# A change to a kernel

A Trainium2 kernel in Tile. Each change is traced through the code before it is run; then its result is given, and at the end why.

## The inputs

From the reference program:

~~~python
kernel_name = 'mk_prb_d2_jaxref_r4_730af6'
~~~

The reference program's inputs, by name, type and shape:

~~~text
L0_attn_x: float32 [1, 4096, 256]
L0_attn_W_q: float32 [256, 256]
L0_attn_W_k: float32 [256, 256]
L0_attn_W_v: float32 [256, 256]
L0_attn_W_g: float32 [256, 256]
L0_attn_W_o: float32 [256, 256]
L0_attn_log_decay: float32 [256]
L0_ffn_expert_sel: float32 [16, 256]
L0_ffn_keys: float32 [16, 256, 128]
L0_ffn_values: float32 [16, 128, 256]
L1_attn_Wg: float32 [4, 256, 256]
L1_attn_bg: float32 [4, 256]
L1_attn_Wv: float32 [4, 256, 256]
L1_attn_bv: float32 [4, 256]
L1_attn_Wd: float32 [4, 256, 256]
L1_attn_bd: float32 [4, 256]
L1_attn_gate_W: float32 [256, 4]
L1_ffn_gate_w: float32 [8, 256]
L1_ffn_gate_b: float32 [8]
L1_ffn_expert_bias: float32 [8]
L1_ffn_w1: float32 [8, 256, 1024]
L1_ffn_b1: float32 [8, 1024]
L1_ffn_w2: float32 [8, 1024, 256]
L1_ffn_b2: float32 [8, 256]
~~~

## The kernel

This version passes the check below.

~~~python
from contextlib import ExitStack
from itertools import cycle, repeat
import numpy as np
import concourse.bass as bass
import concourse.tile as tile
from concourse import mybir
from concourse._compat import with_exitstack
from concourse.masks import make_identity, make_upper_triangular
F32 = mybir.dt.float32
I32 = mybir.dt.int32
AF = mybir.ActivationFunctionType
ALU = mybir.AluOpType
AX = mybir.AxisListType
P = 128
T, D = 4096, 256
DC = D // P
CHUNK = 32
TB = 512
NB = T // TB
HB = TB // 2
NT = TB // P
NTT = T // P
E0, H0 = 16, 128
EG = 4
SG = 2
SEVEN = 7
M = 4
E1, FF = 8, 1024
FC = FF // P
SL = 256
SN = SL // P
NF = (T + E1 * (P - 1)) // SL
MF = (T - E1 * P) // SL
NS = NF + E1
NG = M + E1
EPS = 1e-5
RG = T + P
PADS = E1 * RG
PE, SP, ACT, DVE, POOL = (getattr(mybir.EngineType, k) for k in ("PE", "SP", "Activation", "DVE", "Pool"))
@with_exitstack
def tile_two_layers(
    ctx: ExitStack,
    tc: tile.TileContext,
    x: bass.AP,
    w_qkgvo: bass.AP,
    log_decay: bass.AP,
    e_sel: bass.AP,
    e_keys: bass.AP,
    e_vals: bass.AP,
    w_scan: bass.AP,
    b_scan: bass.AP,
    w_gate: bass.AP,
    gate_b: bass.AP,
    expert_bias: bass.AP,
    w1: bass.AP,
    b1: bass.AP,
    w2: bass.AP,
    b2: bass.AP,
    out: bass.AP,
):
    nc = tc.nc
    const = ctx.enter_context(tc.tile_pool(name="const", bufs=1, side="left"))
    dram = ctx.enter_context(tc.tile_pool(name="dram", bufs=1, space=bass.MemoryType.DRAM))
    res = ctx.enter_context(tc.tile_pool(name="res", bufs=1, side="left"))
    small = ctx.enter_context(tc.tile_pool(name="small", bufs=2, side="left"))
    ident = const.tile([P, P], F32, name="ident")
    make_identity(nc, ident)
    before = const.tile([P, P], F32, name="before")
    make_upper_triangular(nc, before, val=1.0, diag=False)
    ones = const.tile([P, P], F32, name="ones")
    nc.gpsimd.memset(ones, 1.0)
    xs = {}
    def load_x(b):
        xs[b] = res.tile([P, NT, D], F32, name=f"x_{b}", tag="x", bufs=5)
        nc.sync.dma_start(out=xs[b], in_=x[b * TB : (b + 1) * TB, :].rearrange("(n p) d -> p n d", p=P))
    load_x(0)
    dec = const.tile([P, 1], F32, name="dec")
    nc.sync.dma_start(out=dec, in_=log_decay[0:1, 0:1].broadcast_to([P, 1]))
    nc.scalar.activation(dec, dec, AF.Sigmoid)
    step = const.tile([P, P], F32, name="step")
    nc.vector.tensor_scalar(step, ones, dec, None, ALU.mult)
    nc.vector.memset(step.rearrange("p (g c) -> p g c", c=CHUNK)[:, :, 0:1], 0.0)
    mask = const.tile([P, P], F32, name="mask")
    nc.vector.tensor_tensor_scan(mask, step, ident, 0.0, ALU.mult, ALU.add)
    last = res.tile([P, M, DC], F32, name="last")
    iota = const.tile([P, NF], I32, name="iota")
    nc.gpsimd.iota(iota, pattern=[[1, NF]], base=0, channel_multiplier=0)
    count = const.tile([P, NF], F32, name="count")
    nc.vector.tensor_copy(count, iota)
    rank = const.tile([P, E1], F32, name="rank")
    nc.vector.tensor_scalar(rank, count[:, :E1], -1.0, float(E1), ALU.mult, ALU.add)
    ids = const.tile([P, NTT], I32, name="ids")
    nc.gpsimd.iota(ids, pattern=[[P, NTT]], base=0, channel_multiplier=1)
    region = const.tile([P, E1], F32, name="region")
    nc.vector.tensor_scalar(region, count[:, :E1], float(RG), None, ALU.mult)
    run = const.tile([P, E1], F32, name="run")
    nc.vector.tensor_copy(run, region)
    keep = const.tile([P, E1, NT], F32, name="keep")
    nc.vector.memset(keep, 1.0)
    nc.vector.memset(keep[:, :, 0:1], 0.0)
    pad = const.tile([P, D + 1], F32, name="pad")
    nc.gpsimd.memset(pad, 0.0)
    nc.gpsimd.memset(pad[:, D : D + 1].bitcast(I32), T)
    sel_d = [dram.tile([E0, TB], F32, name=f"sel_d_{b}") for b in range(NB)]
    comb_d = [dram.tile([M, TB], F32, name=f"comb_d_{b}") for b in range(NB)]
    xs_d = dram.tile([PADS + SL, D + 1], F32, name="xs_d")
    base_d = dram.tile([T + 1, D], F32, name="base_d")
    def inverse_root(y, var):
        v = small.tile([P, NT], F32, name="v_eps")
        nc.vector.tensor_scalar(v, var, EPS, None, ALU.add)
        bits = small.tile([P, NT], I32, name="bits")
        nc.vector.tensor_scalar(bits, v.bitcast(I32), 1, None, ALU.logical_shift_right)
        nc.vector.tensor_scalar(y.bitcast(I32), bits, -1.0, float(0x5F3759DF), ALU.mult, ALU.add)
        s = small.tile([P, NT], F32, name="newton")
        for _ in range(4):
            nc.vector.scalar_tensor_tensor(s, y, -0.5, y, ALU.mult, ALU.mult)
            nc.vector.tensor_mul(s, s, v)
            nc.vector.scalar_tensor_tensor(y, s, 1.5, y, ALU.add, ALU.mult)
    def layernorm(xt, xn, mv, rstd):
        st = small.tile([P, NT, nc.vector.BN_STATS_DIM], F32, name="st")
        for n in range(NT):
            nc.vector.bn_stats(st[:, n, :], xt[:, n, :])
            nc.vector.bn_aggr(mv[:, n, :], st[:, n, :])
            if n == NT // 2 - 1:
                yield
        inverse_root(rstd, mv[:, :, 1])
        yield
        for n in range(NT):
            nc.vector.tensor_scalar(
                xn[:, n, :D], xt[:, n, :], mv[:, n, 0:1], rstd[:, n : n + 1], ALU.subtract, ALU.mult
            )
    def transposed(ps, banks, dst, src):
        for c in range(DC):
            pt = ps.tile([P, TB], F32, name="pt", tag=next(banks))
            for n in range(NT):
                nc.tensor.transpose(pt[:, n * P : (n + 1) * P], src[:, n, c * P : (c + 1) * P], ident)
            nc.scalar.copy(dst[:, c, :], pt)
            yield
    def first_max(wk, lg, nt, k, name):
        top = wk.tile([P, nt], F32, name=f"top_{name}")
        nc.vector.tensor_reduce(top, lg, AX.X, ALU.max)
        oh = wk.tile([P, nt, k], F32, name=f"oh_{name}")
        nc.vector.tensor_tensor(oh, lg, top.unsqueeze(2).broadcast_to([P, nt, k]), ALU.is_equal)
        nc.vector.tensor_tensor(oh, oh, rank[:, E1 - k :].unsqueeze(1).broadcast_to([P, nt, k]), ALU.mult)
        lead = wk.tile([P, nt], F32, name=f"lead_{name}")
        nc.vector.tensor_reduce(lead, oh, AX.X, ALU.max)
        nc.vector.tensor_tensor(oh, oh, lead.unsqueeze(2).broadcast_to([P, nt, k]), ALU.is_equal)
        return top, oh
    bs = const.tile([P, 3, M, DC], F32, name="bs")
    scan_only = ctx.enter_context(ExitStack())
    sums_only = ctx.enter_context(ExitStack())
    psc1 = ctx.enter_context(tc.tile_pool(name="ps_scan", bufs=1, space=bass.MemoryType.PSUM))
    xn1T = {}
    def blocks(pool, src, name, tag, eng, bufs=2):
        w = pool.tile([P, SG, SEVEN, P], F32, name=name, tag=tag, bufs=bufs)
        for k in range(2):
            for q in range(SG):
                eng.dma_start(out=w[:, q, 2 * k : 2 * k + 2, :], in_=src[k][:, q])
        return w
    def weight_sums(w, eng):
        a11, a12, a21, a22, s4, s2, s3 = (w[:, :, k, :] for k in range(SEVEN))
        eng.tensor_sub(s3, a11, a21)
        eng.tensor_add(a21, a21, a22)
        eng.tensor_sub(s2, a21, a11)
        eng.tensor_sub(s4, a12, s2)
    def column_sums(pool, xT, name, bufs):
        t = pool.tile([P, 4, HB], F32, name=name, tag="sums", bufs=bufs)
        b11, b12, b21, b22 = (xT[:, c, h * HB : (h + 1) * HB] for c in range(DC) for h in range(2))
        nc.gpsimd.tensor_sub(t[:, 0, :], b12, b11)
        nc.gpsimd.tensor_sub(t[:, 1, :], b22, t[:, 0, :])
        nc.gpsimd.tensor_sub(t[:, 2, :], b22, b12)
        nc.gpsimd.tensor_sub(t[:, 3, :], b21, t[:, 1, :])
        return b11, b21, b22, t[:, 3, :], t[:, 0, :], t[:, 1, :], t[:, 2, :]
    def seven(name, w, cols, z, bank, keep):
        def product(k, to, start):
            at = (0, 1, 4, 3, 2, 5, 6)[k - 1]
            for q in range(SG):
                nc.tensor.matmul(
                    to[:, q, :], w[:, q, at, :], cols[k - 1], start=start and q == 0, stop=True,
                    skip_group_check=True,
                )
        px, py = bank(f"px_{name}"), bank(f"py_{name}")
        product(1, px, True)
        product(2, py, True)
        u1 = keep(f"u1_{name}")
        nc.scalar.copy(u1, px)
        nc.vector.tensor_add(z[0][:, :, :HB], py, u1)
        yield
        product(6, px, False)
        pv = bank(f"pv_{name}")
        product(7, pv, True)
        u2 = keep(f"u2_{name}")
        nc.scalar.copy(u2, px)
        yield
        product(5, px, False)
        u4 = keep(f"u4_{name}")
        nc.scalar.copy(u4, px)
        nc.vector.tensor_add(z[1][:, :, HB:], pv, u4)
        yield
        product(3, px, False)
        product(4, pv, False)
        yield px
        nc.vector.tensor_add(z[1][:, :, :HB], pv, u2)
        yield
    PAIRS = [p for m in range(0, M, 2) for p in (((2, m), (2, m + 1)), ((0, m), (1, m)), ((0, m + 1), (1, m + 1)))]
    CHUNKS = 4
    UNITS = len(PAIRS) * CHUNKS
    wsum_d = [dram.tile([P, SG, SEVEN, P], F32, name=f"wsum_d_{s}") for s in range(len(PAIRS))]
    wraw_d = [dram.tile([P, SG, 4, P], F32, name=f"wraw_d_{s}") for s in range(len(PAIRS))]
    scan_w, cols1, pieces = {}, {}, []
    FIRST_PLAIN = (NB - 2) * len(PAIRS) + len(PAIRS) // 2
    def pair(s):
        (i, m), (j, n) = PAIRS[s]
        w = w_scan[:, i : j + 1, m] if m == n else w_scan[:, i, m : n + 1]
        return [w[:, :, :, ec * P : (ec + 1) * P] for ec in range(DC)]
    def scan_weights(i):
        if i in scan_w or i >= NB * len(PAIRS):
            return
        s = i % len(PAIRS)
        if i >= FIRST_PLAIN:
            scan_w[i] = sk.tile([P, SG, 4, P], F32, name=f"wr_{i}", tag="wset", bufs=2)
            nc.sync.dma_start(out=scan_w[i], in_=wraw_d[s])
        else:
            scan_w[i] = sk.tile([P, SG, SEVEN, P], F32, name=f"ws_{i}", tag="wset", bufs=2)
            nc.sync.dma_start(out=scan_w[i], in_=wsum_d[s])
    def scan_sums():
        with tc.tile_pool(name="stage", bufs=1, side="left") as stage:
            w = {}
            for s in range(len(PAIRS) + 2):
                if s < len(PAIRS):
                    w[s] = blocks(stage, pair(s), f"wst_{s}", f"wst_{s}", nc.sync, 1)
                if 0 <= s - 1 < len(PAIRS):
                    nc.sync.dma_start(out=wraw_d[s - 1], in_=w[s - 1][:, :, :4, :])
                if s >= 2:
                    weight_sums(w[s - 2], nc.gpsimd)
                    nc.gpsimd.dma_start(out=wsum_d[s - 2], in_=w[s - 2])
                yield
    def activate(z, src, s, ec, lo, hi):
        for q, (i, m) in enumerate(PAIRS[s]):
            nc.scalar.activation(
                z[ec][:, q, lo:hi], src[:, q, :], AF.Tanh if i == 1 else AF.Sigmoid, bias=bs[:, i, m, ec : ec + 1]
            )
    banks = cycle(("px", "py", "pv"))
    def bank_of(i, name):
        return name if i % 2 or name == "pv" else {"px": "py", "py": "px"}[name]
    def plain(i, z, b, s):
        w = scan_w[i]
        for ec in range(DC):
            for q, (k, m) in enumerate(PAIRS[s]):
                p = psc1.tile([P, TB], F32, name=f"p_{i}_{ec}_{q}", tag=next(banks))
                for c in range(DC):
                    nc.tensor.matmul(
                        p, w[:, q, 2 * ec + c, :], xn1T[b][:, c, :], start=(c == 0), stop=(c == DC - 1)
                    )
                nc.scalar.activation(
                    z[ec][:, q, :], p, AF.Tanh if k == 1 else AF.Sigmoid, bias=bs[:, k, m, ec : ec + 1]
                )
                yield
    def scans(b):
        acc = sk.tile([P, DC, TB], F32, name=f"acc1_{b}", tag="acc1", bufs=2)
        sums[b] = acc
        decays = None
        def decay(z, ec):
            nc.vector.tensor_scalar(z[ec], z[ec], 0.998, 0.001, ALU.mult, ALU.add)
        def gate(z, ec, alone):
            (nc.gpsimd if alone else nc.vector).tensor_mul(z[ec][:, 1, :], z[ec][:, 0, :], z[ec][:, 1, :])
        def scan(z, a, m, ec):
            h = z[ec][:, 1, :]
            state = last[:, m, ec : ec + 1]
            nc.vector.tensor_tensor_scan(h, a[ec][:, m % 2, :], h, 0.0 if b == 0 else state, ALU.mult, ALU.add)
            if b + 1 < NB:
                nc.gpsimd.tensor_copy(state, h[:, TB - 1 : TB])
        def weigh(z, m, ec):
            w, h = z[ec][:, 0, :], z[ec][:, 1, :]
            if m == 0:
                nc.vector.tensor_mul(acc[:, ec, :], h, cb[m])
            else:
                nc.vector.tensor_mul(w, h, cb[m])
                nc.vector.tensor_add(acc[:, ec, :], acc[:, ec, :], w)
        def follow(z, s):
            nonlocal decays
            if PAIRS[s][0][0] == 2:
                decays = z
                pieces.extend(lambda z=z, ec=ec: decay(z, ec) for ec in range(DC))
                return
            m, alone, a = PAIRS[s][0][1], b * len(PAIRS) + s >= FIRST_PLAIN, decays
            for ec in range(DC):
                pieces.append(lambda ec=ec: gate(z, ec, alone))
            for ec in range(DC):
                pieces.append(lambda ec=ec: scan(z, a, m, ec))
                pieces.append(lambda ec=ec: weigh(z, m, ec))
            if s + 1 == len(PAIRS):
                pieces.append(lambda: finished.append(scans_out(b)))
        cb = {}
        for s in range(len(PAIRS)):
            i = b * len(PAIRS) + s
            scan_weights(i)
            scan_weights(i + 1)
            is_decay = PAIRS[s][0][0] == 2
            z = [
                sk.tile([P, SG, TB], F32, name=f"z_{i}_{ec}", tag="za" if is_decay else "zg", bufs=4)
                for ec in range(DC)
            ]
            if is_decay:
                for _, m in PAIRS[s]:
                    cb[m] = sk.tile([P, TB], F32, name=f"cb_{b}_{m}", tag="cb", bufs=4)
                    nc.sync.dma_start(out=cb[m], in_=comb_d[b][m : m + 1, :].broadcast_to([P, TB]))
            if i >= FIRST_PLAIN:
                for _ in plain(i, z, b, s):
                    while late:
                        late.pop()()
                    yield
                follow(z, s)
            else:
                it = seven(
                    f"s{i}", scan_w[i], cols1[b], z,
                    lambda n, i=i: psc1.tile([P, SG, HB], F32, name=n, tag=bank_of(i, n[:2])),
                    lambda n: su.tile([P, SG, HB], F32, name=n, tag="u", bufs=4),
                )
                next(it)
                while late:
                    late.pop()()
                yield
                next(it)
                activate(z, z[0][:, :, :HB], s, 0, 0, HB)
                yield
                next(it)
                yield
                px = next(it)
                activate(z, px, s, 0, HB, TB)
                next(it)
                rest_of(it)
                if s + 1 == len(PAIRS):
                    cols1.pop(b)
                def end(z=z, s=s):
                    activate(z, z[1], s, 1, 0, TB)
                    follow(z, s)
                late.append(end)
                yield
            scan_w.pop(i)
    late = []
    finished = []
    sums = {}
    def scans_out(b):
        acc = sums.pop(b)
        for k in range(NT // 2):
            if k:
                yield
            pt = psc1.tile([P, 2, D], F32, name=f"pt1_{b}_{k}", tag=bank_of(steps_done // CHUNKS, "py"))
            for i in range(2):
                for ec in range(DC):
                    n = 2 * k + i
                    nc.tensor.transpose(
                        pt[:, i, ec * P : (ec + 1) * P], acc[:, ec, n * P : (n + 1) * P], ident
                    )
            nc.vector.tensor_add(xs[b][:, 2 * k : 2 * k + 2, :], xs[b][:, 2 * k : 2 * k + 2, :], pt)
        nc.gpsimd.dma_start(out=base_d[b * TB : (b + 1) * TB, :].rearrange("(n p) d -> p n d", p=P), in_=xs[b])
        yield 0
    def all_scans():
        for b in range(NB):
            yield from scans(b)
    HALF = (1, 2, 2, 1, 1, 2, 2, 1)
    SCANS_AT = [(0,) * E0, (0,) * len(HALF) + HALF] + [HALF + HALF] * (NB - 2)
    scan_steps = all_scans()
    steps_done = 0
    def scan_step(k=1):
        nonlocal steps_done
        for _ in range(k):
            if finished and steps_done % CHUNKS == 2 and next(finished[0], 0) == 0:
                finished.pop(0)
            due = pieces[:3]
            del pieces[:3]
            next(scan_steps)
            steps_done += 1
            for piece in due:
                piece()
    def rest_of(it):
        for _ in it:
            pass
    filled, written = [], []
    def apart(dma, others, reason):
        for other in others:
            tc.declare_no_dep(dma.ins, other.ins, reason=reason)
        others.append(dma)
    ctx.enter_context(tc.manual_schedule(engines={PE, SP, ACT, DVE}))
    with ExitStack() as l0:
        wp = l0.enter_context(tc.tile_pool(name="w0", bufs=1, side="right"))
        wk = l0.enter_context(tc.tile_pool(name="work0", bufs=1, side="right"))
        ps = l0.enter_context(tc.tile_pool(name="ps0", bufs=1, space=bass.MemoryType.PSUM))
        pacc = l0.enter_context(tc.tile_pool(name="pacc", bufs=2, space=bass.MemoryType.PSUM))
        third = cycle(("b", "c", "a"))
        spare = repeat("c")
        es = wp.tile([P, DC, E0], F32, name="es")
        nc.sync.dma_start(out=es, in_=e_sel)
        def load_w(i, pool, **kw):
            w = pool.tile([P, DC, D], F32, name=f"w5_{i}", **kw)
            nc.sync.dma_start(out=w, in_=w_qkgvo[i])
            return w
        wq, wkk = (load_w(i, wk, tag="selb", bufs=3) for i in (0, 1))
        wg, wv, wo = (load_w(i, wp) for i in (2, 3, 4))
        load_x(1)
        keys, vals, ksum_d = {}, {}, []
        def key_sums(i):
            g = i % (E0 // EG)
            if i in keys or i >= NB * (E0 // EG):
                return
            if i < E0 // EG:
                group = e_keys[:, g * EG : (g + 1) * EG].rearrange("p (q i) c h -> p q i c h", i=2)
                keys[i] = blocks(wp, [group[:, :, k] for k in range(2)], f"keys_{i}", "keys", nc.sync)
                ksum_d.append(dram.tile([P, SG, SEVEN, H0], F32, name=f"ksum_d_{g}"))
                if i > 1:
                    first_sums(i)
            else:
                keys[i] = wp.tile([P, SG, SEVEN, H0], F32, name=f"keys_{i}", tag="keys", bufs=2)
                nc.sync.dma_start(out=keys[i], in_=ksum_d[g])
        def first_sums(i):
            weight_sums(keys[i], nc.gpsimd if i else nc.vector)
            nc.gpsimd.dma_start(out=ksum_d[i], in_=keys[i])
        def values(i):
            g = i % (E0 // EG)
            if i in vals or i >= NB * (E0 // EG):
                return
            vals[i] = wp.tile([P, EG, D], F32, name=f"vals_{i}", tag="vals", bufs=2)
            nc.sync.dma_start(out=vals[i], in_=e_vals[:, g * EG : (g + 1) * EG])
        for i in range(2):
            key_sums(i)
            values(i)
        gate_w_sb = const.tile([P, DC, NG], F32, name="gate_w_sb")
        nc.sync.dma_start(out=gate_w_sb, in_=w_gate)
        gbias = const.tile([P, 2, E1], F32, name="gbias")
        nc.sync.dma_start(out=gbias[:, 0, :], in_=gate_b.broadcast_to([P, E1]))
        nc.sync.dma_start(out=gbias[:, 1, :], in_=expert_bias.broadcast_to([P, E1]))
        def load_late():
            nc.gpsimd.dma_start(out=bs, in_=b_scan)
            for n in range(SN):
                nc.gpsimd.dma_start(out=xs_d[PADS + n * P : PADS + (n + 1) * P, :], in_=pad)
            nc.gpsimd.dma_start(out=base_d[T : T + 1, :], in_=pad[0:1, :D])
        wqk = wp.tile([P, DC, D], F32, name="wqk")
        def fold():
            raw = []
            for j, w in enumerate((wq, wkk)):
                r = wk.tile([P, DC, D], F32, name=f"raw_{j}", tag=f"proj{j}")
                pt = ps.tile([P, DC, D], F32, name=f"ptw_{j}", tag=next(third))
                for ec in range(DC):
                    for c in range(DC):
                        nc.tensor.transpose(
                            pt[:, ec, c * P : (c + 1) * P], w[:, c, ec * P : (ec + 1) * P], ident
                        )
                nc.vector.tensor_copy(r, pt)
                raw.append(r)
            pw = ps.tile([P, DC, D], F32, name="pw", tag=next(third))
            for c in range(DC):
                for ec in range(DC):
                    nc.tensor.matmul(
                        pw[:, c, :], raw[0][:, ec, c * P : (c + 1) * P], raw[1][:, ec, :],
                        start=(ec == 0), stop=(ec == DC - 1),
                    )
            nc.vector.tensor_copy(wqk, pw)
        def norm0(b, out):
            xn = wk.tile([P, NT, D], F32, name=f"xn_{b}", tag="xn")
            mv = small.tile([P, NT, 2], F32, name="mv")
            rstd = small.tile([P, NT], F32, name="rstd")
            yield from layernorm(xs[b], xn, mv, rstd)
            yield
            xnT = wk.tile([P, DC, TB], F32, name=f"xnT_{b}", tag="xnT", bufs=2)
            yield from transposed(ps, third if b == 0 else spare, xnT, xn)
            for n in range(NT):
                nc.gpsimd.tensor_add(xs[b][:, n, :], xs[b][:, n, :], xn[:, n, :])
            psel = ps.tile([P, TB], F32, name=f"psel_{b}", tag=next(third if b == 0 else spare))
            for c in range(DC):
                nc.tensor.matmul(psel[:E0, :], es[:, c, :], xnT[:, c, :], start=(c == 0), stop=(c == DC - 1))
            sel = wk.tile([E0, TB], F32, name=f"sel_{b}", tag="sel", bufs=1)
            nc.scalar.activation(sel, psel[:E0, :], AF.Sigmoid)
            nc.sync.dma_start(out=sel_d[b], in_=sel)
            out[b] = xnT
            yield
        def attention0(b, xnT):
            proj = []
            banks = cycle(("b", "c", "a"))
            for i, w in enumerate((wqk, wg)):
                t = wk.tile([P, DC, TB], F32, name=f"proj{i}_{b}", tag=f"proj{i}")
                for ec in range(DC):
                    pp = ps.tile([P, TB], F32, name=f"pp{i}_{b}_{ec}", tag=next(banks))
                    for c in range(DC):
                        nc.tensor.matmul(
                            pp, w[:, c, ec * P : (ec + 1) * P], xnT[:, c, :], start=(c == 0), stop=(c == DC - 1)
                        )
                    if i == 1:
                        nc.scalar.activation(t[:, ec, :], pp, AF.Sigmoid)
                    else:
                        nc.scalar.copy(t[:, ec, :], pp)
                proj.append(t)
            yT, gT = proj
            pst = ps.tile([P, NT, P], F32, name=f"pst_{b}", tag=next(banks))
            for n in range(NT):
                for c in range(DC):
                    nc.tensor.matmul(
                        pst[:, n, :], xnT[:, c, n * P : (n + 1) * P], yT[:, c, n * P : (n + 1) * P],
                        start=(c == 0), stop=(c == DC - 1),
                    )
            sT = wk.tile([P, NT, P], F32, name=f"sT_{b}", tag="sT")
            nc.vector.tensor_tensor(sT, pst, mask.unsqueeze(1).broadcast_to([P, NT, P]), ALU.mult)
            v = wk.tile([P, NT, D], F32, name=f"v_{b}", tag="proj0")
            for h in range(NT // 2):
                pv = ps.tile([P, 2, D], F32, name=f"pv_{b}_{h}", tag=next(banks))
                for k in range(2):
                    n = 2 * h + k
                    for c in range(DC):
                        nc.tensor.matmul(
                            pv[:, k, :], xnT[:, c, n * P : (n + 1) * P], wv[:, c, :],
                            start=(c == 0), stop=(c == DC - 1),
                        )
                nc.scalar.copy(v[:, 2 * h : 2 * h + 2, :], pv)
            yield
            for ec in range(DC):
                po = ps.tile([P, TB], F32, name=f"po_{b}_{ec}", tag="bc"[ec])
                for n in range(NT):
                    nc.tensor.matmul(
                        po[:, n * P : (n + 1) * P], v[:, n, ec * P : (ec + 1) * P], sT[:, n, :], start=True, stop=True
                    )
                nc.vector.tensor_tensor(gT[:, ec, :], po, gT[:, ec, :], ALU.mult)
            yield gT
        def selection(b, g):
            sb = []
            for i in range(2):
                t = wk.tile([P, SG, TB], F32, name=f"selb_{b}_{g}_{i}", tag="selb", bufs=3)
                nc.sync.dma_start(
                    out=t,
                    in_=sel_d[b][g * EG : (g + 1) * EG, :]
                    .rearrange("(q i) t -> i q t", i=2)[i].partition_broadcast(P),
                )
                sb.append(t)
            return sb
        NB_G = E0 // EG
        def experts0(b, cols, selb0, att, beside):
            acc = [pacc.tile([P, 2, D], F32, name=f"acc_{b}_{h}", tag="acc") for h in range(NT // 2)]
            rs = {}
            def scores(g):
                selb = selb0 if g == 0 else selection(b, g)
                r = [wk.tile([P, SG, TB], F32, name=f"rs_{b}_{g}_{i}", tag="rs", bufs=3) for i in range(2)]
                rs[g] = r
                def selected(i, src, lo, hi):
                    nc.vector.scalar_tensor_tensor(
                        r[i][:, :, lo:hi], src, 0.0, selb[i][:, :, lo:hi], ALU.max, ALU.mult
                    )
                it = seven(
                    f"{b}_{g}", keys.pop(NB_G * b + g), cols, r,
                    lambda n: ps.tile([P, SG, HB], F32, name=n, tag={"px": "a", "py": "c", "pv": "b"}[n[:2]]),
                    lambda n: wk.tile([P, SG, HB], F32, name=n, tag=n[:2]),
                )
                next(it)
                key_sums(NB_G * b + g + 1)
                yield
                next(it)
                yield
                next(it)
                selected(0, r[0][:, :, :HB], 0, HB)
                yield
                px = next(it)
                selected(0, px, HB, TB)
                next(it)
                selected(1, r[1], 0, TB)
                rest_of(it)
                yield
            def into(n, lhsT, rhs, first, stop):
                nc.tensor.matmul(
                    acc[n // 2][:, n % 2, :], lhsT, rhs, start=first and n % 2 == 0, stop=stop, skip_group_check=True
                )
            def gated(n):
                for c in range(DC):
                    into(n, og[:, c, n * P : (n + 1) * P], wo[:, c, :], c == 0, False)
            ahead = scores(0)
            next(ahead)
            og = next(att)
            next(ahead)
            gated(0)
            next(ahead)
            gated(1)
            gated(2)
            gated(3)
            next(ahead)
            k = 0
            for g in range(E0 // EG):
                ahead = scores(g + 1) if g + 1 < E0 // EG else iter(())
                r = rs.pop(g)
                values(NB_G * b + g + 1)
                val = vals.pop(NB_G * b + g)
                for i in range(2):
                    for q in range(SG):
                        next(ahead, None)
                        for n in range(NT):
                            into(
                                n, r[i][:, q, n * P : (n + 1) * P], val[:, SG * q + i, :], False, k == E0 - 1
                            )
                        for step in beside.get(k, ()):
                            step()
                        k += 1
            for h in range(NT // 2):
                at = xs[b][:, 2 * h : 2 * h + 2, :]
                nc.vector.tensor_add(at, at, acc[h])
        def norm1(b):
            xn = wk.tile([P, NT, D + 1], F32, name=f"xn1_{b}", tag="xn1")
            mv = small.tile([P, NT, 2], F32, name="mv")
            rstd = small.tile([P, NT], F32, name="rstd")
            rest_of(layernorm(xs[b], xn, mv, rstd))
            nc.gpsimd.tensor_copy(xn[:, :, D : D + 1].bitcast(I32), ids[:, b * NT : (b + 1) * NT].unsqueeze(2))
            yield
            xn1T[b] = sk.tile([P, DC, TB], F32, name=f"xn1T_{b}", tag="xn1T", bufs=2)
            side = spare if b + 1 < NB else third
            yield from transposed(ps, side, xn1T[b], xn)
            if b * len(PAIRS) < FIRST_PLAIN:
                cols1[b] = column_sums(su, xn1T[b], f"sums1_{b}", 2)
            pl = ps.tile([P, NT, NG], F32, name=f"pl_{b}", tag=next(side))
            for n in range(NT):
                for c in range(DC):
                    nc.tensor.matmul(
                        pl[:, n, :], xn1T[b][:, c, n * P : (n + 1) * P], gate_w_sb[:, c, :],
                        start=(c == 0), stop=(c == DC - 1),
                    )
            lg = small.tile([P, NT, NG], F32, name="lg")
            nc.vector.tensor_copy(lg, pl)
            for k in range(2):
                nc.vector.tensor_tensor(
                    lg[:, :, M:], lg[:, :, M:], gbias[:, k, :].unsqueeze(1).broadcast_to([P, NT, E1]), ALU.add
                )
            v1, oh1 = first_max(small, lg[:, :, :M], NT, M, "m1")
            rest = small.tile([P, NT, M], F32, name="rest")
            nc.vector.scalar_tensor_tensor(rest, oh1, -3.0e38, lg[:, :, :M], ALU.mult, ALU.add)
            yield
            v2, oh2 = first_max(small, rest, NT, M, "m2")
            ex = small.tile([P, NT], F32, name="ex")
            nc.vector.tensor_sub(ex, v2, v1)
            yield
            den = small.tile([P, NT], F32, name="den")
            nc.scalar.activation(den, ex, AF.Sigmoid, scale=-1.0)
            nc.scalar.activation(ex, ex, AF.Sigmoid)
            comb = small.tile([P, M, NT], F32, name="comb")
            comb_v = comb.rearrange("p m n -> p n m")
            nc.vector.tensor_tensor(comb_v, oh1, den.unsqueeze(2).broadcast_to([P, NT, M]), ALU.mult)
            nc.vector.tensor_tensor(oh2, oh2, ex.unsqueeze(2).broadcast_to([P, NT, M]), ALU.mult)
            nc.vector.tensor_add(comb_v, comb_v, oh2)
            _, oh = first_max(small, lg[:, :, M:], NT, E1, "e")
            yield
            pct = ps.tile([P, P + 2 * NT * E1], F32, name=f"pct_{b}", tag=next(side))
            nc.tensor.transpose(pct[: M * NT, :P], comb.rearrange("p m n -> p (m n)"), ident)
            pr = pct[:, P:].rearrange("p (k n e) -> p k n e", k=2, n=NT)
            for k, w in enumerate((before, ones)):
                nc.tensor.matmul(
                    pr[:, k].rearrange("p n e -> p (n e)"), w, oh.rearrange("p n e -> p (n e)"), start=True, stop=True
                )
            combT = small.tile([M * NT, P], F32, name="combT")
            nc.vector.tensor_copy(combT, pct[: M * NT, :P])
            nc.sync.dma_start(out=comb_d[b].rearrange("m (n p) -> (m n) p", p=P), in_=combT)
            prs = small.tile([P, 2, NT, E1], F32, name="prs")
            nc.vector.tensor_copy(prs, pr)
            tot = prs[:, 1].rearrange("p n e -> p e n")
            upto = small.tile([P, E1, NT], F32, name="upto")
            nc.vector.tensor_copy(upto, tot)
            nc.vector.tensor_tensor_scan(
                upto.rearrange("p e n -> p (e n)"), keep.rearrange("p e n -> p (e n)"),
                upto.rearrange("p e n -> p (e n)"), 0.0, ALU.mult, ALU.add,
            )
            nc.vector.tensor_sub(tot, upto, tot)
            nc.vector.tensor_tensor(tot, tot, run.unsqueeze(2).broadcast_to([P, E1, NT]), ALU.add)
            row = small.tile([P, NT, E1], F32, name="row")
            nc.vector.tensor_add(row, prs[:, 0], prs[:, 1])
            nc.vector.tensor_mul(row, row, oh)
            pos = small.tile([P, NT], F32, name="pos")
            nc.vector.tensor_reduce(pos, row, AX.X, ALU.add)
            pos_i = small.tile([P, NT], I32, name="pos_i")
            nc.vector.tensor_copy(pos_i, pos)
            nc.vector.tensor_add(run, run, upto[:, :, NT - 1])
            for n in range(NT):
                to = nc.gpsimd.indirect_dma_start(
                    out=xs_d, out_offset=bass.IndirectOffsetOnAxis(ap=pos_i[:, n : n + 1], axis=0),
                    in_=xn[:, n, :], in_offset=None,
                )
                apart(to, filled, "tokens' rows differ")
            yield
        xnT = {}
        first = l0.enter_context(ExitStack())
        first.enter_context(tc.manual_schedule(engines={POOL}))
        rest_of(norm0(0, xnT))
        fold()
        for i in range(2):
            first_sums(i)
        for b in range(NB):
            cols = column_sums(wk, xnT[b], f"sums_{b}", 1)
            selb0 = selection(b, 0)
            if b > 0:
                back = norm1(b - 1)
                next(back)
            att = attention0(b, xnT[b])
            next(att)
            if b + 2 < NB:
                load_x(b + 2)
            if b == 0:
                load_late()
            beside = {e: [] for e in range(E0)}
            for e, k in enumerate(SCANS_AT[b]):
                if k:
                    beside[e].append(lambda k=k: scan_step(k))
            if b > 0:
                for e in (0, 1, 2, 3, 4, 6):
                    beside[e].append(lambda: next(back))
            if b + 1 < NB:
                ahead = norm0(b + 1, xnT)
                for e in (5, 7, 8, 9, 10, 13):
                    beside[e].append(lambda: next(ahead))
            if b == 0:
                kept = scan_sums()
                for e in range(6, 6 + len(PAIRS) + 2):
                    beside[e].append(lambda: next(kept))
            if b == 1:
                beside[0].append(lambda: scan_weights(0))
            experts0(b, cols, selb0, att, beside)
            if b == 0:
                first.close()
                rest_of(kept)
                sk = scan_only.enter_context(tc.tile_pool(name="scan", bufs=1, side="left"))
                su = sums_only.enter_context(tc.tile_pool(name="scan_sums", bufs=1, side="left"))
        back = norm1(NB - 1)
        next(back)
        scan_step(6)
        next(back)
        next(back)
        next(back)
        scan_step(2)
        next(back)
        scan_step(1)
        next(back)
        scan_step(3)
        rest_of(back)
        scan_step(3)
    sums_only.close()
    table_only = ctx.enter_context(ExitStack())
    tb = table_only.enter_context(tc.tile_pool(name="table", bufs=1, side="left"))
    wk = ctx.enter_context(tc.tile_pool(name="work1", bufs=1, side="right"))
    ps = ctx.enter_context(tc.tile_pool(name="ps1", bufs=5, space=bass.MemoryType.PSUM))
    NC = T // SL
    run_i = const.tile([P, E1], I32, name="run_i")
    nc.vector.tensor_copy(run_i, run)
    def fill():
        for e in range(E1):
            r = nc.sync.value_load(run_i[0:1, e : e + 1], min_val=e * RG, max_val=e * RG + T)
            to = nc.sync.dma_start(out=xs_d[bass.ds(r, P), :], in_=pad)
            apart(to, filled, "an expert's next rows are no token's")
            if e % 2:
                yield
    ends_filled = fill()
    cnt = tb.tile([P, E1], F32, name="cnt")
    nc.vector.tensor_sub(cnt, run, region)
    half = tb.tile([P, NC], F32, name="half")
    nc.vector.tensor_scalar(half, count[:, :NC], float(SL), float(P), ALU.mult, ALU.add)
    above = tb.tile([P, E1, NC], F32, name="above")
    nc.vector.tensor_tensor(
        above, cnt.unsqueeze(2).broadcast_to([P, E1, NC]), half.unsqueeze(1).broadcast_to([P, E1, NC]), ALU.is_gt
    )
    slots = tb.tile([P, 2, E1], F32, name="slots")
    nc.vector.tensor_reduce(slots[:, 0, :], above, AX.X, ALU.add)
    full = tb.tile([P, E1], F32, name="full")
    nc.vector.tensor_scalar(full, slots[:, 0, :], float(SL), None, ALU.mult)
    nc.vector.tensor_tensor(slots[:, 1, :], cnt, full, ALU.is_gt)
    ends = tb.tile([P, 2, E1], F32, name="ends")
    for k in range(2):
        nc.vector.tensor_tensor_scan(ends[:, k, :], ones[:, :E1], slots[:, k, :], 0.0, ALU.mult, ALU.add)
    next(ends_filled)
    scan_step(3)
    past = tb.tile([P, NS, E1], F32, name="past")
    for k, lo, n in ((0, 0, NF), (1, NF, E1)):
        nc.vector.tensor_tensor(
            past[:, lo : lo + n, :], ends[:, k, :].unsqueeze(1).broadcast_to([P, n, E1]),
            count[:, :n].unsqueeze(2).broadcast_to([P, n, E1]), ALU.is_le,
        )
    owner = tb.tile([P, NS], F32, name="owner")
    nc.vector.tensor_reduce(owner, past, AX.X, ALU.add)
    nc.vector.tensor_scalar(owner, owner, float(E1 - 1), None, ALU.min)
    owner_i = const.tile([P, NS], I32, name="owner_i")
    nc.vector.tensor_copy(owner_i, owner)
    next(ends_filled)
    scan_step(3)
    lead = tb.tile([P, 2, E1], F32, name="lead")
    nc.vector.tensor_sub(lead[:, 0, :], slots[:, 0, :], ends[:, 0, :])
    nc.vector.scalar_tensor_tensor(lead[:, 0, :], lead[:, 0, :], float(SL), region, ALU.mult, ALU.add)
    nc.vector.tensor_add(lead[:, 1, :], full, region)
    more = tb.tile([P, 2, E1 - 1], F32, name="more")
    nc.vector.tensor_sub(more, lead[:, :, 1:], lead[:, :, : E1 - 1])
    part = tb.tile([P, NS, E1 - 1], F32, name="part")
    for k, lo, n in ((0, 0, NF), (1, NF, E1)):
        nc.vector.tensor_tensor(
            part[:, lo : lo + n, :], past[:, lo : lo + n, : E1 - 1],
            more[:, k, :].unsqueeze(1).broadcast_to([P, n, E1 - 1]), ALU.mult,
        )
    at = tb.tile([P, NS], F32, name="at")
    nc.vector.tensor_reduce(at, part, AX.X, ALU.add)
    nc.vector.scalar_tensor_tensor(at[:, :NF], count, float(SL), at[:, :NF], ALU.mult, ALU.add)
    nc.vector.tensor_tensor(at[:, NF:], at[:, NF:], lead[:, 1, 0:1].broadcast_to([P, E1]), ALU.add)
    none = tb.tile([P, NS], F32, name="none")
    nc.vector.tensor_scalar(none, at, -1.0, float(PADS), ALU.mult, ALU.add)
    nc.vector.tensor_mul(none, none, past[:, :, E1 - 1])
    nc.vector.tensor_add(at, at, none)
    at_i = const.tile([P, NS], I32, name="at_i")
    nc.vector.tensor_copy(at_i, at)
    used_i = const.tile([P, 2], I32, name="used_i")
    nc.vector.tensor_copy(used_i, ends[:, :, E1 - 1])
    sets = {}
    def places(pool, **kinds):
        for name, (shape, n) in kinds.items():
            sets.setdefault(name, [])
            sets[name].append([pool.tile(shape, F32, name=f"{name}_{len(sets[name])}_{k}") for k in range(n)])
    def placed(name):
        return lambda j: sets[name][0][j % len(sets[name][0])] if j < NF else sets[name][1][j % len(sets[name][1])]
    w1p, w2p, b1p, b2p, xrp, xTp, brp = (placed(k) for k in ("w1p", "w2p", "b1p", "b2p", "xrp", "xTp", "brp"))
    places(
        wk, w1p=([P, DC, FF], 3), w2p=([P, FC, D], 3), b1p=([P, FC], 3), b2p=([P, D], 3),
        xrp=([P, SN, D + 1], 4), xTp=([P, DC, SL], 2), brp=([P, SN, D], 2),
    )
    places(wk, xrp=([P, 1, D + 1], 4), xTp=([P, DC, P], 2), brp=([P, 1, D], 2))
    def parts(j):
        return SN if j < NF else 1
    def weights(j):
        e = nc.sync.value_load(owner_i[0:1, j : j + 1], min_val=0, max_val=E1 - 1)
        nc.sync.dma_start(out=w1p(j), in_=w1[bass.ds(e, 1)].rearrange("o p c f -> p (o c) f"))
        nc.sync.dma_start(out=w2p(j), in_=w2[bass.ds(e, 1)].rearrange("o p c d -> p (o c) d"))
        nc.sync.dma_start(out=b1p(j), in_=b1[bass.ds(e, 1)].rearrange("o p c -> p (o c)"))
        nc.sync.dma_start(out=b2p(j), in_=b2[bass.ds(e, 1), :].broadcast_to([P, D]))
    def slot_rows(j):
        r = nc.sync.value_load(at_i[0:1, j : j + 1], min_val=0, max_val=PADS)
        nc.sync.dma_start(
            out=xrp(j)[:, : parts(j), :],
            in_=xs_d[bass.ds(r, parts(j) * P), :].rearrange("(n p) d -> p n d", p=P),
        )
    def token(j, n):
        return bass.IndirectOffsetOnAxis(ap=xrp(j)[:, n, D : D + 1].bitcast(I32), axis=0)
    def base_rows(j):
        for n in range(parts(j)):
            nc.gpsimd.indirect_dma_start(out=brp(j)[:, n, :], out_offset=None, in_=base_d, in_offset=token(j, n))
    def slot(j):
        w1s, w2s, b1s, b2s = w1p(j), w2p(j), b1p(j), b2p(j)
        sn = parts(j)
        xr, xT, br = xrp(j), xTp(j)[:, :, : sn * P], brp(j)[:, :sn, :]
        px = ps.tile([P, DC, sn * P], F32, name=f"px_{j}", tag="ps")
        for c in range(DC):
            for n in range(sn):
                nc.tensor.transpose(px[:, c, n * P : (n + 1) * P], xr[:, n, c * P : (c + 1) * P], ident)
        if j == 0:
            nc.scalar.copy(xT, px)
        else:
            nc.vector.tensor_copy(xT, px)
        yield
        hT = wk.tile([P, FC, sn * P], F32, name=f"hT_{j}", tag="hT", bufs=2)
        for f in range(FC):
            ph = ps.tile([P, sn * P], F32, name=f"ph_{j}_{f}", tag="ps")
            for c in range(DC):
                nc.tensor.matmul(
                    ph, w1s[:, c, f * P : (f + 1) * P], xT[:, c, :], start=(c == 0), stop=(c == DC - 1)
                )
            if f % 2 == 0:
                nc.scalar.activation(hT[:, f, :], ph, AF.Relu, bias=b1s[:, f : f + 1])
            else:
                nc.vector.tensor_scalar(hT[:, f, :], ph, b1s[:, f : f + 1], 0.0, ALU.add, ALU.max)
            if f % (FC // 2) == FC // 2 - 1:
                yield
        y = wk.tile([P, sn, D], F32, name=f"y_{j}", tag="y", bufs=3)
        for n in range(sn):
            py = ps.tile([P, D], F32, name=f"py_{j}_{n}", tag="ps")
            for f in range(FC):
                nc.tensor.matmul(
                    py, hT[:, f, n * P : (n + 1) * P], w2s[:, f, :], start=(f == 0), stop=(f == FC - 1)
                )
            nc.vector.tensor_add(y[:, n, :], py, b2s)
        yield
        nc.gpsimd.tensor_add(y, y, br)
        for n in range(sn):
            to = nc.gpsimd.indirect_dma_start(
                out=out, out_offset=token(j, n), in_=y[:, n, :], in_offset=None, bounds_check=T - 1, oob_is_err=False
            )
            apart(to, written, "tokens' rows differ")
        yield
    scan_step(NB * UNITS - steps_done - 3 * CHUNKS + 1)
    weights(0)
    next(ends_filled)
    scan_step(CHUNKS)
    rest_of(ends_filled)
    for j in range(3):
        slot_rows(j)
    weights(1)
    scan_step(2 * CHUNKS - 1)
    rest_of(scan_steps)
    while pieces:
        pieces.pop(0)()
    cur, behind = slot(0), None
    next(cur)
    used = [nc.values_load(used_i[0:1, k : k + 1], min_val=0, max_val=n) for k, n in ((0, NF), (1, E1))]
    taken = ExitStack()
    for j in range(NF):
        if j >= MF:
            taken.enter_context(tc.If(used[0] > j))
        if j + 2 < NF:
            weights(j + 2)
        if 0 < j < NF - 2:
            slot_rows(j + 2)
        next(cur)
        if j == 0:
            rest_of(finished.pop(0))
        next(cur)
        if j == 0:
            base_rows(0)
        if behind:
            rest_of(behind)
        if j == 0:
            table_only.close()
            scan_only.close()
            tl = ctx.enter_context(tc.tile_pool(name="tails", bufs=1, side="left"))
            places(tl, w1p=([P, DC, FF], 3), w2p=([P, FC, D], 3), b1p=([P, FC], 3), b2p=([P, D], 3))
        if j == MF - 1:
            for k in range(3):
                slot_rows(NF + k)
            weights(NF)
            base_rows(NF)
            tail = slot(NF)
            next(tail)
        if j + 1 < NF:
            base_rows(j + 1)
            ahead = slot(j + 1)
            next(ahead)
        next(cur)
        behind = cur
        if j + 1 >= MF:
            rest_of(behind)
            behind = None
        if j == MF - 1:
            weights(NF + 1)
        cur = ahead
    taken.close()
    for j in range(NF, NS):
        taken.enter_context(tc.If(used[1] > j - NF))
        if j + 2 < NS:
            weights(j + 2)
        if j + 3 < NS:
            slot_rows(j + 3)
        next(tail)
        next(tail)
        if j + 1 < NS:
            base_rows(j + 1)
            ahead = slot(j + 1)
            next(ahead)
        rest_of(tail)
        tail = ahead
    taken.close()
def _laid_out(inputs):
    a = {k: np.asarray(v) for k, v in inputs.items()}
    def rows(w):
        w = w.reshape(*w.shape[:-2], -1, P, w.shape[-1])
        return np.swapaxes(w, -3, -2)
    qkgvo = [a[f"L0_attn_W_{k}"].T for k in "qkgvo"]
    scan = np.stack([a[f"L1_attn_W{k}"] for k in "gvd"])
    bias = np.stack([a[f"L1_attn_b{k}"] for k in "gvd"])
    return {
        "x": a["L0_attn_x"].reshape(T, D),
        "w_qkgvo": rows(np.stack(qkgvo)),
        "log_decay": a["L0_attn_log_decay"].reshape(1, D),
        "e_sel": rows(a["L0_ffn_expert_sel"].T),
        "e_keys": np.moveaxis(rows(a["L0_ffn_keys"]), 1, 0),
        "e_vals": np.moveaxis(a["L0_ffn_values"], 1, 0),
        "w_scan": np.moveaxis(rows(scan), 2, 0),
        "b_scan": np.moveaxis(bias.reshape(3, M, DC, P), 3, 0),
        "w_gate": rows(np.concatenate([a["L1_attn_gate_W"], a["L1_ffn_gate_w"].T], axis=1)),
        "gate_b": a["L1_ffn_gate_b"].reshape(1, E1),
        "expert_bias": a["L1_ffn_expert_bias"].reshape(1, E1),
        "w1": rows(a["L1_ffn_w1"]),
        "b1": np.swapaxes(a["L1_ffn_b1"].reshape(E1, FC, P), 1, 2),
        "w2": rows(a["L1_ffn_w2"]),
        "b2": a["L1_ffn_b2"],
    }
def kernel(**inputs):
    import concourse.bacc as bacc
    from concourse.bass_utils import run_bass_kernel_spmd
    nc = bacc.Bacc("TRN2", target_bir_lowering=False, num_devices=1)
    arrays, args = {}, []
    for name, a in _laid_out(inputs).items():
        a = np.ascontiguousarray(a)
        arrays[f"in_{name}_dram"] = a
        args.append(
            nc.dram_tensor(f"in_{name}_dram", a.shape, mybir.dt.from_np(a.dtype), kind="ExternalInput").ap()
        )
    args.append(nc.dram_tensor("out_dram", (T, D), F32, kind="ExternalOutput").ap())
    with tile.TileContext(nc) as tc:
        tile_two_layers(tc, *args)
    r = run_bass_kernel_spmd(nc, [arrays], core_ids=[0])
    return r.results[0]["out_dram"].reshape(1, T, D)
~~~

## The check

Each version is built for the chip and then run in the instruction-level simulator with its race detector on. The run must end, and the outputs must be finite and agree with the reference within bounds. A version can fail by a data race, a semaphore race, a deadlock, NaN or inf, wrong values, a read of memory that it has not written, or a refusal by the build. The simulator fills memory that was never written with NaN and refuses most reads of bytes that still belong to an earlier tile. Tile gives a tile its slot at its first write; tiles of one tag take their slots in the order in which the code first writes them, while other ready work may be reordered; a deadlock over slots is found when the kernel is built.

## Change 1, to the kernel above

~~~diff
--- before.py
+++ after.py
@@ -368,8 +368,9 @@
         for _ in range(k):
             if finished and steps_done % CHUNKS == 2 and next(finished[0], 0) == 0:
                 finished.pop(0)
-            due = pieces[:3]
-            del pieces[:3]
+            n = 2 if len(pieces) > 4 else 1
+            due = pieces[:n]
+            del pieces[:n]
             next(scan_steps)
             steps_done += 1
             for piece in due:
~~~

### Trace

1. The diff has one hunk, in `scan_step`. The number of queued closures taken from `pieces` per step goes from 3 to `n = 2 if len(pieces) > 4 else 1`. This moves the point in program order at which `decay`, `gate`, `scan`, `weigh` and `finished.append(scans_out(b))` are traced. It touches tags `za` (bufs=4), `zg` (bufs=4), `cb` (bufs=4), `acc1` (bufs=2), `last`, the `finished` list, `xs[b]` (tag `x`, bufs=5) and `base_d`. No operand, shape or engine changes.

2. Supply. PAIRS has 6 entries: decay, gate, gate, decay, gate, gate. Each pair lasts CHUNKS=4 steps, so UNITS=24 and the total is 192. `follow` adds 2 pieces for a decay pair, 6 for a gate pair, and 7 for s=5. That makes 29 per block. FIRST_PLAIN = 36+3 = 39.

3. Timing for a `seven` pair at steps t..t+3. `late.append(end)` happens in step t+3. `end` runs in step t+4, after `next(it)` has made the first write of the next pair's `z[0]`. `due` is cut before `next(scan_steps)`, so the new pieces are available from t+5. Each batch therefore gets four drains before the next batch becomes available.

4. Queue length per window, block 0:
- Pair 0's batch: 2→1→0.
- Pair 1's batch: 6→4→3→2→1.
- Pair 2's batch: 7→5→3→2→1.
- Pair 3's batch: 3→0.
- Pair 4's batch: 6→1.
- Pair 5's batch: 1+7=8→6→4→3→2.
- Block 1, pair 0's batch: 4→3→2→1→0.

The pattern then repeats, so the backlog is bounded at two pieces.

5. Tag `zg`. Pairs 1 and 2 fill the four slots, and pair 4 reuses pair 1's. The last piece of pair 1 (steps 4–7, window 9–12) runs at step 13. Pair 4 first writes at step 16, so this is clear.
- Pair 2: window 13–16, leftover `weigh(ec=1)` at step 17. Pair 5 first writes at step 20.
- Pair 4: window 21–24, leftover at step 25. Next block's pair 1 starts at step 28.
- Pair 5: window 25–28. The two left are `weigh(ec=1)` at 29 and the append at 30. Next block's pair 2 starts at 32.

Every reader is traced before the reusing write.

6. Tag `za`. Pair 0's tiles are reused by next block's pair 0 at step 24, and their last reader is pair 2's `scan` at step 16. Pair 3's tiles are last read at step 28 and reused at 36. Both close with margin.

7. Tag `cb` and the closure over `cb`. `cb` is a dict per `scans(b)` call. `cb[0]` and `cb[1]` are last read at steps 13 and 17, and their slots are rewritten at 24. `cb[3]` is last read at 29 and rewritten at 36. The queue is FIFO, so `decay` precedes `scan`, the `m == 0` write of `acc` precedes the adds, and `last` is copied in block b before block b+1 reads it.

8. `finished`. The append now runs at step 24b+30. It used to run at 24b+27: 7 pieces, taken as 3, 3, 1 at steps 25–27. `scans_out` advances only when `steps_done % CHUNKS == 2`, checked at the head of the step. Before the change it ran at 30 and 34. Now step 30 still finds the list empty, so it runs at 34 and 38, four steps late.

9. Does the later release of `xs[b]` block `load_x`? SCANS_AT gives block 1 12 steps, and blocks 2 onward 24 each. Before block B starts, 12+24(B−2) steps are done. `load_x(b+5)` reuses the slot of `xs[b]` and is issued on the manually scheduled SP queue at the start of block b+3, at 24b+36 steps done.
- Before the change, step 24b+34 held the last add and the `base_d` DMA, ahead of the load.
- Now the second half of `scans_out(b)` is traced at step 24b+38, after the load.
- For b=0, `load_x(5)` at block 3 waits for the release of `xs[0]`.

10. What follows that load on SP? `ahead = scores(0)` calls `key_sums`, then the loop over `g` in `experts0` calls `values(NB_G * b + g + 1)`. `values(12)` was already loaded in block 2. `key_sums(13)` and `values(13)` are not needed until g=1. HALF gives 1, 2, 2 steps at e=0, 1, 2: step 36, then 37–38, then 39–40. So step 38 falls at e=1. Its transposes and add come at the head of the step, and they follow steps 36 and 37 on PE and DVE.

11. Do steps 36 and 37 need an SP DMA queued behind the load? Step 36 opens pair i=9, which is s=3, a decay pair.
- `scan_weights(9)` was prefetched at step 32.
- `scan_weights(10)` and `cb[2]`, `cb[3]` are issued behind the load, but are first used at step 40 or later.
- `selb0` precedes the load.
- `next(back)` at e=0 does only transposes and their `nc.scalar.copy`.
- `late` runs pair 8's `activate`.

Nothing traced ahead of step 38 waits on those DMAs. The Pool DMA of `xs[0]` then frees the slot. `xs[5]` is first read at block 4, e=5, so no cycle forms. The same holds for b=1 and b=2.

12. Plain pairs and the tail. `follow` runs at the start of the next pair's first step, so the window timing is the same.
- `scans_out(6)`: append at step 174, run at 178 and 182, both below 192.
- Pair 47's batch arrives in `rest_of(scan_steps)`, and `while pieces` drains it.
- `finished.pop(0)` at j=0 then yields block 7, before `base_rows(0)`.

The `py` bank keeps the same phase, and `bank_of` follows the parity of the current pair, 9 at step 38.

13. Weighing. No fault follows from these steps. The riskiest new ordering is `load_x(b+5)` waiting on SP for a release traced two steps later. It is closed because `next(finished[0], 0)` runs at the head of step 38 and needs nothing queued behind the load. The forecast is a pass, with a deadlock found at build as the residual risk.

Verdict before the run: it passes the check (chance of passing: 66 in 100).

### Result

The version deadlocked.

~~~text
DeadlockException: Deadlock detected!
Tile x_5_2174 (needed by I-2175, InstDMACopy from kernel.py::75) is waiting for a slot of tag 'x' of pool 'res' (bufs=5); all of that tag's slots are held by x_0_78, x_1_167, x_2_331, x_3_811, x_4_1416.
Tile xn1_3_2862 (needed by I-2896, InstTensorCopy from kernel.py::607) is waiting for a slot of tag 'xn1' of pool 'work0' (bufs=1); all of that tag's slots are held by xn1_2_2097.
If the tiles on a line above must be live at the same time, raise bufs= for their tag or give some of them another tag.
  line 989, in kernel: with tile.TileContext(nc) as tc:
~~~

## Trying a fix

`load_x(5)` in block 3 waits for the `x` slot held by `x_0`; the blocked `xn1_3` copy is likely a consequence. `xs[0]` is released by the second half of `scans_out(0)`, at step 38, at e=1. The load blocks SP, and `key_sums(13)`, issued inside `scores(0)`, stands behind it. Step 10 is wrong: `scores(1)` starts at k=0 and its first products need `keys_13`, ahead of step 38's transposes on the in-order PE queue. That closes a cycle. The limit `len(pieces) > 4` sets it off: pairs 1 and 2 leave one piece, pair 5 leaves two, so the append runs in step 30, past that step's check. A repair can append by step 29, giving halves at 30 and 34. Halving sooner does so and keeps the gentler drain.

~~~diff
--- before.py
+++ after.py
@@ -369,5 +369,5 @@
             if finished and steps_done % CHUNKS == 2 and next(finished[0], 0) == 0:
                 finished.pop(0)
-            n = 2 if len(pieces) > 4 else 1
+            n = 2 if len(pieces) > 3 else 1
             due = pieces[:n]
             del pieces[:n]
~~~

Six pieces now drain as 4, 2, 1, 0. Pair 5's seven drain as 5, 3, 2, 1, so the append runs in step 29 and `xs[b]` is released at step 24b+34, ahead of `load_x(b+5)` at 24b+36. Every `scan` and `weigh` closes within its four steps, before `zg`, `za` and `cb` slots are reused. The last batches end in `while pieces`. The remaining risk is another slot cycle from moved DVE work; it looks small. Chance of passing: 90 in 100.

The patched version passed the check.

The pass confirms that an append in step 29 is enough; the drain still takes one or two pieces, though two at a queue of four. The patch cures the cycle at its source, for the check; the patched version was not run on a chip. "Every `scan` and `weigh` closes within its four steps" misses pairs 46 and 47, which end in `while pieces`. Still fragile: `load_x(b + 2)` stays two steps behind the release.

## Why change 1 failed

The rule: when a load waits for a slot on an ordered queue, nothing behind it on that queue may be needed by work that stands, on another ordered queue, ahead of an instruction that the slot's release needs. `manual_schedule(engines={PE, SP, ACT, DVE})` fixes these orders, and Tile's slot rule makes the load wait for the last reader.

Before the change, three pieces per step placed the append in step 27, and the second half of `scans_out(b)` at 24b+34, two steps ahead of the load that reuses the slot. No DMA behind the load could then hold up the release.

On a chip. The build stops while the instructions are being ordered, so no program exists and nothing reaches a chip.

The trace in hindsight. Steps 8 and 9 found the inversion with correct numbers: load at 36, second half at 38. Step 10 dismissed it: "`key_sums(13)` and `values(13)` are not needed until g=1." That holds for `values(13)` only, because `ahead = scores(g + 1)` and `next(ahead, None)` come before `into` and before `beside.get(k, ())`.

Step 11 examined the scan steps, `selb0`, `next(back)` and `late`, and skipped the expert work between them. So "Nothing traced ahead of step 38 waits on those DMAs" and "no cycle forms" are false. Its "The same holds for b=1 and b=2" is false too: `load_x(6)` and `load_x(7)` are traced at 60 and 84 steps done, ahead of the second halves at 62 and 86, with the same kind of keys load behind them. Step 13's closure fails for the same reason. The counts of step 4, on which step 8 rests, hold.

To carry over. When a change delays a tile's last reader past the load that reuses its slot on a manually scheduled queue, list every DMA issued behind that load and find its first consumer in trace order, including generators advanced one group ahead. One consumer that stands on an ordered engine ahead of an instruction that the release needs, as the products with `keys_13` stand on PE ahead of step 38's transposes, closes a cycle.
